# A change to a kernel

A Trainium2 kernel in raw Bass. Each change is traced through the code before it is run; then its result is given, and at the end why.

## The inputs

From the reference program:

~~~python
kernel_name = 'mk_conv_seq_d4_conv_nchw512_r2_6983b7'
~~~

The reference program's inputs, by name, type and shape:

~~~text
x: float32 [8, 256, 32, 32]
L0_conv_w_proj: float32 [256, 768]
L0_conv_b_proj: float32 [768]
L0_conv_w_out: float32 [256, 256]
L0_conv_b_out: float32 [256]
L1_conv_gn_w: float32 [256]
L1_conv_gn_b: float32 [256]
L1_conv_wq: float32 [256, 256]
L1_conv_bq: float32 [256]
L1_conv_wk: float32 [256, 256]
L1_conv_bk: float32 [256]
L1_conv_wv: float32 [256, 256]
L1_conv_bv: float32 [256]
L1_conv_wo: float32 [256, 256]
L1_conv_bo: float32 [256]
L2_conv_f_w: float32 [256, 256]
L2_conv_f_b: float32 [256]
L2_conv_g_w: float32 [256, 256]
L2_conv_g_b: float32 [256]
L2_conv_h_w: float32 [256, 256]
L2_conv_h_b: float32 [256]
L2_conv_o_w: float32 [256, 256]
L2_conv_o_b: float32 [256]
L3_conv_w_qk: float32 [256, 256]
L3_conv_b_qk: float32 [256]
L3_conv_w_v: float32 [256, 256]
L3_conv_b_v: float32 [256]
L3_conv_mix_weight: float32 [2, 32]
L3_conv_w_out: float32 [256, 256]
L3_conv_bn_weight: float32 [256]
L3_conv_bn_bias: float32 [256]
~~~

## The kernel

This version passes the check below. Parts that the changes do not touch are left out, as marked.

~~~python
from contextlib import ExitStack
import concourse.bass as bass
from concourse import mybir
F32 = mybir.dt.float32
F32R = mybir.dt.float32r
ALU = mybir.AluOpType
ACT = mybir.ActivationFunctionType
X = mybir.AxisListType.X
P = 128
B = 8
C = 256
N = 1024
CT = C // P
NT = N // P
# ... lines 15 to 24 left out
UNITS = [(g, half) for g in range(NG) for half in range(2)]
# ... lines 26 to 28 left out
SLOTS = 3
WIN = 16
POOLED = 16
N2 = POOLED * POOLED
# ... lines 33 to 61 left out
def tensor_steps():
    s = []
    for u in UNITS:
# ... lines 65 to 70 left out
        s += [("pv0", *u, NT - 1), ("m0", *next_unit(*u)), ("den0", *u)] if next_unit(*u) else (
# ... lines 72 to 78 stand in the diff
        s += [("m", layer), ("st", layer, 0), ("st", layer, 1)]
        for n in range(2, NT):
            s += [("st", layer, n), ("pv", layer, n - 2)]
# ... lines 82 to 91 stand in the diff
    s = []
# ... lines 93 to 97 left out
            s += [("res_hi", *last_unit(*u))] if last_unit(*u) and jt == 2 else []
# ... lines 99 to 117 stand in the diff
    for u in UNITS:
        last, following = last_unit(*u), next_unit(*u)
# ... lines 120 to 132 left out
    for layer in (1, 2):
# ... lines 134 to 145 left out
        for n in range(NT - 1):
            s += [("rec", layer, 0)] if n == 5 else []
# ... lines 148 to 154 stand in the diff
        s += [("stat", 2, 1, ct) for ct in range(CT)] if layer == 1 else []
# ... lines 156 to 167 stand in the diff
def pool_steps():
    s = []
    for u in UNITS:
        s += [("rows0", *last_unit(*u))] if last_unit(*u) else []
# ... lines 172 to 178 stand in the diff
    if kind in ("s0", "max0"):
# ... lines 180 to 186 stand in the diff
        self.names, self.count, self.place = names, len(names), {n: k + 1 for k, n in enumerate(names)}
        self.head = {n for n in names if of_head(n)}
    def at(self, batch, *name):
        return (batch + (name not in self.head)) * self.count + self.place[name]
    def in_turn(self, turn, *name):
        return (turn + 1) * self.count + self.place[name]
    def start(self, head=True, body=True):
        self.todo = list(self.names)
        self.made = [n for n in self.names if (head if n in self.head else body)]
    def one(self, *name):
        assert self.made.pop(0) == name, name
        steps = self.todo.index(name) + 1
        del self.todo[:steps]
        return steps
def last_readers(name):
    kind, rest = name[0], name[1:]
# ... lines 203 to 209 stand in the diff
        "gn": ("vector", "offset", 1),
# ... lines 211 to 217 stand in the diff
                    L2_h_b, L2_o_w, L2_o_b, L3_w_qk, L3_b_qk, L3_w_v, L3_b_v, L3_mix, L3_w_out,
                    L3_bn_w, L3_bn_b, out):
    tensor, scalar, vector, gps = (Steps(f()) for f in (tensor_steps, scalar_steps, vector_steps, pool_steps))
    tiles = [n for n in tensor.names if not n[0].startswith("pv")]
    place = {n: k for k, n in enumerate(tiles)}
    home, rings = {}, {"whole": 0, "rows": 0, "scores": 0}
    for n in tiles:
        kind, unit, looped = n[0], n[1:3], False
        if kind in ("st0", "den0"):
# ... lines 227 to 229 left out
        elif kind == "m0":
# ... lines 231 to 238 stand in the diff
            home[n] = ((2, 0), (3, 1 - n[2]), (2, 1))[rings[ring] % 3]
# ... lines 240 to 263 left out
    x_v = x.rearrange("b (t p) h w -> b p t (h w)", p=P)
# ... lines 265 to 269 left out
    with ExitStack() as ctx:
# ... lines 271 to 274 left out
        def share(*uses):
            made = {}
            for use in uses[:-1]:
                with ExitStack() as short:
                    for name, shape, dt in use:
                        made[name] = short.enter_context(nc.sbuf_tensor(name, shape, dt))
            for name, shape, dt in uses[-1]:
                made[name] = sb(name, shape, dt)
            return made
# ... lines 284 to 307 left out
        max_in = sb("max_in", [P, N], F32R)
# ... lines 309 to 324 stand in the diff
                       [("qk_r", [P, CT, 2, 2, N], F32R)])
        stage, p0, qk_r, fin_qk = (shared[n] for n in ("stage", "p0", "qk_r", "fin_qk"))
        shared = share([("vh", [P, NT, C], F32R), ("vl", [P, NT, C], F32R), ("ph", [P, 2, N], F32R),
# ... lines 328 to 343 stand in the diff
        pv = ctx.enter_context(nc.psum_tensor("pv", [P, N], F32))
        def where(*name):
            k, half = home[name]
            t = (*tile, pv)[k]
            return t[:] if half is None else t[:, half * HALF:(half + 1) * HALF]
        names = ["bq0", "bk0", "bv0", "bo0", "gnw", "gnb", "bq1", "bk1", "bv1", "bo1", "bq2", "bk2",
                 "bv2", "bo2", "b3", "bnw", "bnb", "bvo0", "bvo1", "bvo2", "scale", "shift", "bnscale", "bnshift"]
        def col(name, ct=None):
            k = 2 * names.index(name)
            return cols[:, k:k + 2] if ct is None else cols[:, k + ct:k + ct + 1]
# ... lines 354 to 360 left out
        kbar, larger, mix_sum, mix_rec, mix_pi = (pairs[:, 22 + 2 * k:24 + 2 * k] for k in range(5))
        logits, mix_e, logits_in = pairs[:, 32:36], pairs[:, 36:40], pairs[:, 40:44]
        win = sb("win", [P, NT * C // WIN])
        win_r = sb("win_r", [P, NT * C // WIN])
# ... lines 365 to 367 left out
        vector_done = sem("vector_done"); pool_done = sem("pool_done")
        w3_kept = sem("w3_kept"); w3_back = sem("w3_back")
        x_loaded = sem("x_loaded"); act_loaded = sem("act_loaded")
# ... lines 371 to 381 left out
        def _(sp):
# ... lines 383 to 406 left out
            def key_ones(g):
                sp.dma_start(stack[IMAX:K0, g, 1].rearrange("p h (a n) -> p (h a) n", n=P).bitcast(F32),
                             ones[0:NMAX, :].rearrange("p (a n) -> p a n", a=1)
                             .broadcast_to((NMAX, G * N // P, P))).then_inc(key_ones_in[g], 16)
            def stack_parts(g):
                parts = qk_r[:, g].rearrange("p t s n -> p (t s) n")
                for h in range(G):
                    for k, pair in enumerate((slice(0, 4, 2), slice(0, 4, 3), slice(1, 3))):
                        sp.dma_start(stack[D * k:D * k + D, g, :, h, :].bitcast(F32),
# ... lines 416 to 429 stand in the diff
                key_ones(0)
                sp.wait_ge(vector_done, vector.at(n, "qk0_lo", 1, 0))
                stack_parts(0)
# ... lines 433 to 439 stand in the diff
                    sp.dma_start(z_dram[n], act[:]).then_inc(z_stored, 16)
                    sp.wait_ge(z_stored, 16 * n)
                sp.dma_start(act[:], x_v[n]).then_inc(act_loaded, 16)
# ... lines 443 to 455 left out
                    sp.wait_ge(tensor_done, tensor.at(B - 1, "smt", 1))
# ... lines 457 to 466 left out
        def _(pool):
# ... lines 468 to 485 left out
            for m, w in ((gn_avg, 8), (heads_mask, D)):
# ... lines 487 to 489 left out
                note(pe.affine_select(out=v, in_=v, compare_op=ALU.is_ge, fill=0.0, base=w - 1,
# ... lines 491 to 499 stand in the diff
                        pe.tensor_tensor(rows0[:], rec0[:].rearrange("p (a n) -> p a n", a=1).broadcast_to((P, HT, P)),
                                         seg_own[:].rearrange("p (t a) -> p t a", a=1).broadcast_to((P, HT, P)), ALU.mult
                                         ).then_inc(pool_done, gps.one("rows0", *last_unit(*u)))
# ... lines 503 to 527 left out
                for k in range(10):
# ... lines 529 to 537 left out
                    for ct in range(CT):
# ... lines 539 to 545 left out
                        pe.tensor_tensor(o, i0, i1, op).then_inc(pool_done, gps.one("pool", k, ct))
                pool.wait_ge(vector_done, vector.at(b, "win_rec", 0))
                w4 = NT * C // WIN // 2
# ... lines 549 to 555 stand in the diff
            ID = ACT.Identity
            def tile_wait(b, *name):
                act_e.wait_ge(tensor_done, tensor.at(b, *name))
                return where(*name)
# ... lines 560 to 587 left out
            sc.activation(b3_parts[:], b3row[:, 0:C], ID).then_inc(setup_scalar, 1)
            act_e.wait_ge(setup_tensor, 12)
            sc.activation(pairs[:, 46:47], ones[:, 0:1], ID).then_inc(scalar_ready, 1)
            def turn(b, first=False, last=False):
                scalar.start(not last, not first)
                def x_hi(k, ct):
# ... lines 594 to 607 stand in the diff
                        act_e.wait_ge(tensor_done, tensor.at(b, "den0", *u))
                    elif adder(*u, max(jt, 1), pair) == "pool":
                        act_e.wait_ge(pool_done, gps.at(b, "add0", *u, max(jt, 1), pair))
# ... lines 611 to 617 left out
                        act_e.wait_ge(tensor_done, tensor.at(b, "pv0", *former[0], former[1]))
# ... lines 619 to 629 left out
                    act_e.wait_ge(tensor_done, tensor.at(b, "pv0", g, half, NT - 1))
# ... lines 631 to 655 left out
                for layer in (1, 2) if not first else ():
# ... lines 657 to 664 left out
                    for t in range(2):
                        for ct in range(CT):
# ... lines 667 to 672 stand in the diff
                    def feat_hi(k):
                        dst = side[:, 0] if layer == 1 else xh
# ... lines 675 to 683 left out
                    def pv_out(half):
# ... lines 685 to 688 left out
                    scale = float(C) ** -0.5 if layer == 1 else 1.0
                    for n in range(NT):
# ... lines 691 to 696 left out
                        scores = tile_wait(b, "st", layer, n)
                        for name in ("exp_hi", "exp") if n < NT - 1 else ("exp", "exp_hi"):
                            dst = ph if name == "exp_hi" else p12
                            sc.activation(dst[:, n % 2, :], scores, ACT.Exp, scale=scale
# ... lines 701 to 707 stand in the diff
                        v_hi(2, 0)
                    feat_hi(1)
                def kt_exp(k):
# ... lines 711 to 719 stand in the diff
                        act_e.wait_ge(x3_stored, 16 * b + 16)
                        act_e.wait_ge(pool_done, gps.at(b, "pool", 9, CT - 1))
                        act_e.wait_ge(vector_done, vector.at(b, "stat", 3, 1, CT - 1))
                    sc.activation((zlast if last else act)[:, ct, :], z, ID
                                  ).then_inc(scalar_done, scalar.one("z_kept", ct))
                head, body = not last, not first
                if first:
# ... lines 727 to 732 stand in the diff
                    if body:
# ... lines 734 to 755 stand in the diff
            with act_e.Fori(0, B - 1) as b:
                turn(b)
            turn(B - 1, last=True)
            act_e.wait_ge(bn_steps, 3)
            sc.activation(y2, veps, ACT.Sqrt).then_inc(bn_steps, 1)
            act_e.wait_ge(bn_steps, 11)
            for b in FIN_ORDER:
# ... lines 763 to 765 left out
                for ct in range(CT):
                    sc.activation(z[:, ct, :], z[:, ct, :], ID, bias=col("bnshift", ct),
                                  scale=col("bnscale", ct)).then_inc(bn_scaled, 1)
        @block.vector
        def _(dve):
            ve = nc.vector
            TT, STT, TS = ve.tensor_tensor, ve.scalar_tensor_tensor, ve.tensor_scalar
# ... lines 773 to 814 left out
            def turn(b, first=False, last=False):
                vector.start(not last, not first)
                def own(*step):
                    dve.wait_ge(vector_done, vector.in_turn(b, *step))
                def batch_of(step):
                    return b + 1 if of_head(step) else b
                def tile_wait(*name):
                    dve.wait_ge(tensor_done, tensor.at(batch_of(name), *name))
                    return where(*name)
                def scalar_wait(*step):
                    dve.wait_ge(scalar_done, scalar.at(batch_of(step), *step))
# ... lines 826 to 832 stand in the diff
                    STT(qk_r[:, g, t, 1, :], tile[slot("qk0", t, g)][:], col(("bq0", "bk0")[t], g),
                        f(qk_r[:, g, t, 0, :]), ALU.add, ALU.subtract).then_inc(vector_done, vector.one("qk0_lo", t, g))
                def max0(g, h, it):
                    t = tile_wait("s0", g, h, it)
# ... lines 837 to 940 left out
                for layer in (1, 2) if not first else ():
# ... lines 942 to 949 left out
                        t = tile_wait("gn")
# ... lines 951 to 953 left out
                        dve.wait_ge(tensor_done, tensor.at(b, "pv_groups"))
# ... lines 955 to 1037 left out
                    for n in range(NT - 1):
# ... lines 1039 to 1045 left out
                        if n == 3:
# ... lines 1047 to 1053 stand in the diff
                    feat_lo(layer + 1, 0)
# ... lines 1055 to 1066 left out
                    t = tile_wait("kt", k)
                    w, wm = kw[:, k * W4:(k + 1) * W4, :], win[:, k * W4:(k + 1) * W4]
                    w_in = t.rearrange("p (w e) -> p w e", e=WIN)
                    ve.tensor_reduce(wm, w_in, X, ALU.max).then_inc(vector_done, vector.one("win_max", k))
                    own("win_max", k)
                    TT(w, w_in, wide(wm), ALU.subtract).then_inc(vector_done, vector.one("kt_sub", k))
                def windows(k):
                    w, ws = kw[:, k * W4:(k + 1) * W4, :], win[:, k * W4:(k + 1) * W4]
                    wr = win_r[:, k * W4:(k + 1) * W4]
                    scalar_wait("kt_exp", k)
                    ve.tensor_reduce(ws, w, X, ALU.add).then_inc(vector_done, vector.one("win_sum", k))
                    own("win_sum", k)
                    ve.reciprocal(wr, ws).then_inc(vector_done, vector.one("win_rec", k))
                def softmax(k):
# ... lines 1081 to 1094 stand in the diff
                        row = slice(2 * b + k, 2 * b + k + 1) if last else bass.ds(2 * b + k, 1)
                        ve.bn_stats(bn_rows[:, ct, row, :], (zlast if last else act)[:, ct, k * HALF:(k + 1) * HALF]
                                    ).then_inc(vector_done, vector.one("z_stat", ct, k))
                head, body = not last, not first
# ... lines 1099 to 1110 left out
                if head:
# ... lines 1112 to 1122 stand in the diff
                       heads_mask[:].rearrange("p (a n) -> p a n", a=1).broadcast_to((P, CT, P)), ALU.mult
# ... lines 1124 to 1132 stand in the diff
                    TT(larger, logits_in[:, 0:2], logits_in[:, 2:4], ALU.max).then_inc(vector_done, vector.one("mix", 1))
                    own("mix", 1)
                    TT(logits[:, 0:2], logits_in[:, 0:2], larger, ALU.subtract).then_inc(vector_done, vector.one("mix", 2))
                    TT(logits[:, 2:4], logits_in[:, 2:4], larger, ALU.subtract).then_inc(vector_done, vector.one("mix", 3))
                    scalar_wait("mix_exp")
                    TT(mix_sum, mix_e[:, 0:2], mix_e[:, 2:4], ALU.add).then_inc(vector_done, vector.one("mix_sum"))
                    own("mix_sum")
                    ve.reciprocal(mix_rec, mix_sum).then_inc(vector_done, vector.one("mix_rec"))
# ... lines 1141 to 1158 stand in the diff
                    max_rows(*UNITS[0])
# ... lines 1160 to 1189 left out
        def _(pe):
            mm = nc.tensor.matmul
            halves = [slice(0, HALF), slice(HALF, N)]
            def three(out, lhs, rhs, first=True, last=True, low=None):
                n = len(lhs[0])
                for m, (a, c) in enumerate(((0, 0), (1, 0), (0, 1))):
                    if c and low:
                        low()
                    for kt_ in range(n):
                        ins = mm(out, lhs[a][kt_], rhs[c][kt_], start=first and kt_ == 0 and m == 0,
                                 stop=last and kt_ == n - 1 and m == 2)
                return ins
# ... lines 1202 to 1240 left out
            def turn(b, first=False, last=False):
# ... lines 1242 to 1244 left out
                def scalar_wait(*step):
                    pe.wait_ge(scalar_done, scalar.at(batch_of(step), *step))
                def vector_wait(*step):
                    pe.wait_ge(vector_done, vector.at(batch_of(step), *step))
                def free(*name, but=None):
                    for engine, count in leavers(b, *name, first=first, last=last):
                        if engine == but:
                            continue
                        pe.wait_ge(scalar_done if engine == "scalar" else vector_done, count)
                    return where(*name)
                kts = range(CT)
                def qk0(t, g):
# ... lines 1257 to 1263 stand in the diff
                        pe.wait_ge(stacked[g][h], 48 * batch_of(("s0", g, h, it)) + 48)
# ... lines 1265 to 1299 left out
                    ins.then_inc(tensor_done, tensor.one("pv0", g, half, jt))
# ... lines 1301 to 1329 left out
                def out0(k):
                    o = free("out0", k)
                    for g, part_w, part in ((0, 0, 0), (0, 1, 0), (0, 0, 1), (1, 0, 0), (1, 1, 0), (1, 0, 1)):
                        if (g, part_w) == (1, 0):
                            if part == 0:
                                scalar_wait("res_hi", 1, k)
                            else:
                                if k == 0:
                                    pe.wait_ge(pool_done, gps.at(b, "res_lo", 1, 0))
                                else:
                                    vector_wait("res_lo", 1, k)
                        for ct in range(CT):
                            ins = mm(o[:, halves[ct]], (wo0h, wo0l)[part_w][:, g, ct * P:(ct + 1) * P],
                                     side[:, part, g, halves[k]], start=(g, part_w, part) == (0, 0, 0),
# ... lines 1344 to 1353 stand in the diff
                    former, following = last_unit(*u), next_unit(*u)
# ... lines 1355 to 1376 left out
                for layer in (1, 2) if not first else ():
# ... lines 1378 to 1383 left out
                           ).then_inc(tensor_done, tensor.one("gn"))
                        vector_wait("gn")
                        mm(o[:, 4:6], gn_avg[:], gsq, start=False, stop=True
                           ).then_inc(tensor_done, tensor.one("pv_groups"))
                    def v_tile(k):
# ... lines 1389 to 1393 left out
                        for q in range(4):
                            j = slice((4 * k + q) * P, (4 * k + q + 1) * P)
                            ins = three(o[:, q * C:(q + 1) * C], [[v[:, kt_, j] for kt_ in kts] for v in feat],
                                        [[w[:, kt_, :] for kt_ in kts] for w in (wh, wl)])
                        ins.then_inc(tensor_done, tensor.one("v", layer, k))
# ... lines 1399 to 1404 stand in the diff
                            o = free("qk", layer, t, ct)
                            for k, s in enumerate(halves):
                                low = None
                                if t == 0 and ct == 0:
                                    scalar_wait("norm_hi", layer, k, CT - 1)
                                    low = lambda: vector_wait("norm_lo", layer, k, CT - 1)
# ... lines 1411 to 1439 left out
                    def values(n):
                        half, jp = divmod(n, 4)
                        scalar_wait("exp_hi", layer, n)
                        vector_wait("exp_lo", layer, n)
                        if n == 4:
# ... lines 1445 to 1450 stand in the diff
                                ins = three(pv[:, halves[ct]], [[v[:, j, ct * P:(ct + 1) * P]] for v in (vh, vl)],
# ... lines 1452 to 1488 left out
                    ins.then_inc(tensor_done, tensor.one("kt", k))
# ... lines 1490 to 1497 left out
                    ins.then_inc(tensor_done, tensor.one("qv"))
# ... lines 1499 to 1509 left out
                    ins.then_inc(tensor_done, tensor.one("mt"))
                def g_tile():
                    vector_wait("kbar")
                    o = free("g")
                    for ct in range(CT):
                        mm(o[:, ct * C:(ct + 1) * C], mtm[:, ct, :], wo3[:, ct, :], start=True, stop=True)
                    mm(o[:, HALF:HALF + 2], mix_own[:], kbar, start=True, stop=True)
                    mm(o[:, HALF + 2:HALF + 4], mix_other[:], kbar, start=True, stop=True
                       ).then_inc(tensor_done, tensor.one("g"))
                def smt_tile(ct):
                    if ct == 0:
                        pe.wait_ge(pool_done, gps.at(b, "sm", 0))
                        vector_wait("sm", 1)
                    o = free("smt", ct)
                    for nt in range(NT):
                        ins = nc.tensor.transpose(o[:, nt * P:(nt + 1) * P], kt[:, nt, ct * P:(ct + 1) * P], ident[:])
# ... lines 1526 to 1549 stand in the diff
                    kt_tile(1)
                    qv_tile()
                if head:
# ... lines 1553 to 1569 stand in the diff
                    m0(*UNITS[0])
# ... lines 1571 to 1595 left out
~~~

## The check

Each version is built for the chip and then run in the instruction-level simulator with its race detector on. The run must end, and the outputs must be finite and agree with the reference within bounds. A version can fail by a data race, a semaphore race, a deadlock, NaN or inf, wrong values, a read of memory that it has not written, or a refusal by the build. The simulator fills memory that was never written with NaN and refuses most reads of bytes that still belong to an earlier tile.

## Change 1, to the kernel above

~~~diff
--- before.py
+++ after.py
@@ -72,7 +72,7 @@
             [("den0", *u), ("pv0", *u, NT - 1)])
     s += [("ex0", *UNITS[-1]), ("out0", 1)]
     for layer in (1, 2):
-        s += [("gn",), ("pv_groups",)] if layer == 1 else [("v", 2, 0)]
+        s += [("gn",), ("pv_groups",)] if layer == 1 else [("v", 2, 0), ("v0", 0), ("v0", 1)]
         s += [("qk", layer, t, ct) for t in range(2) for ct in range(CT)]
         s += [("v", 1, 0)] if layer == 1 else []
         s += [("s", layer, it) for it in range(NT)] + [("v", layer, 1)]
@@ -82,10 +82,9 @@
             s += [("den", layer, 0)] if n == 5 else []
         s += [("pv", layer, NT - 2)]
         s += [("den", layer, 1), ("pv", layer, NT - 1)]
-    s += [("kt", 0), ("qk0", 0, 0), ("qk0", 1, 0), ("kt", 1), ("qv",), ("qk0", 0, 1), ("mt",), ("qk0", 1, 1), ("g",)]
+    s += [("kt", 0), ("qk0", 0, 0), ("qk0", 1, 0), ("kt", 1), ("qv",), ("qk0", 0, 1), ("mt",)]
     for k in range(G * HT):
-        s += {0: [("smt", 0)], 2: [("smt", 1)], 4: [("z", 0)], 6: [("z", 1)], 8: [("v0", 0)], 10: [("v0", 1)],
-              12: [("v0", 2)], 14: [("v0", 3)]}.get(k, [])
+        s += {2: [("g",), ("qk0", 1, 1), ("smt", 0)], 4: [("smt", 1)], 6: [("z", 0)], 9: [("z", 1)]}.get(k, [])
         s += [("s0", *rows_of(UNITS[0], k))]
     return s + [("m0", *UNITS[0])]
 def scalar_steps():
@@ -99,19 +98,21 @@
     s += [("pv0_out", *UNITS[-1]), ("res_hi", *UNITS[-1])]
     for layer in (1, 2):
         s += [("std", layer)] + [("norm_hi", layer, k, ct) for k in range(2) for ct in range(CT)]
-        s += [("qk_hi", layer, t, ct) for t in range(2) for ct in range(CT)]
+        for t in range(2):
+            for ct in range(CT):
+                s += [("qk_hi", layer, t, ct)] + ([("v0_kept", ct)] if (layer, t) == (2, 0) else [])
         s += [("v_hi", 1, 0)] if layer == 1 else []
         s += [("v_hi", layer, 1), ("exp_table", layer)]
         for n in range(NT - 1):
             s += [("exp_hi", layer, n), ("exp", layer, n)]
             s += [("pv_out", layer, 0)] if n == NT // 2 else []
-            s += [("x_hi", n // 2, n % 2)] if layer == 2 and n < 4 else []
+            s += [("x_hi", n // 2, n % 2)] if layer == 1 and n < 4 else []
         s += [("feat_hi", layer + 1, 0, ct) for ct in range(CT)] + [("exp", layer, NT - 1), ("exp_hi", layer, NT - 1)]
         s += [("pv_out", layer, 1)] + ([("v_hi", 2, 0)] if layer == 1 else [])
         s += [("feat_hi", layer + 1, 1, ct) for ct in range(CT)]
-    s += [("qk0_hi", 0, 0), ("kt_exp", 0), ("qk0_hi", 1, 0), ("kt_exp", 1), ("qk0_hi", 0, 1), ("qk0_hi", 1, 1)]
-    s += [("mix_exp",), ("g_hi", 0), ("g_hi", 1), ("smt_hi", 0), ("smt_hi", 1), ("z_kept", 0), ("z_kept", 1)]
-    s += [("v0_kept", k) for k in range(4)]
+    s += [("qk0_hi", 0, 0), ("kt_exp", 0), ("qk0_hi", 1, 0), ("kt_exp", 1), ("qk0_hi", 0, 1), ("qk0_full", 0)]
+    s += [("mix_exp",), ("g_kept", 0), ("g_kept", 1), ("qk0_hi", 1, 1), ("qk0_full", 1)]
+    s += [("smt_kept", 0), ("smt_kept", 1), ("z_kept", 0), ("z_kept", 1)]
     return s + [("max_cols", *UNITS[0], t) for t in range(HT)]
 def vector_steps():
     s = []
@@ -148,7 +149,7 @@
             s += [("out", layer, 0), ("x", layer, 0, 0), ("x", layer, 0, 1)] if n == 6 else []
             s += [("exp_lo", layer, n)] + ([("add", layer, n)] if n % 4 else [])
             s += [("fold", layer)] if n == 3 else []
-            s += [("x_lo", n // 2, n % 2)] if layer == 2 and n < 4 else []
+            s += [("x_lo", n // 2, n % 2)] if layer == 1 and n < 4 else []
         s += [("stat", layer + 1, 0, ct) for ct in range(CT)] + [("feat_lo", layer + 1, 0, ct) for ct in range(CT)]
         s += [("add", layer, NT - 1), ("exp_lo", layer, NT - 1)]
         s += [("rec", layer, 1), ("out", layer, 1), ("x", layer, 1, 0), ("x", layer, 1, 1)]
@@ -156,12 +157,11 @@
     s += [("feat_lo", 3, 1, ct) for ct in range(CT)]
     s += [("win_max", 0), ("kt_sub", 0)] + [("qk0_lo", 0, 0)]
     s += [("stat", 3, 1, ct) for ct in range(CT)] + [("mv", 3, 0), ("mv", 3, 1), ("qk0_lo", 1, 0)]
-    s += [("win_max", 1), ("kt_sub", 1), ("qv_in",), ("win_sum", 0), ("win_rec", 0), ("win_sum", 1), ("win_rec", 1)]
-    s += [("mt_in",), ("kbar",), ("sm", 1), ("qk0_lo", 0, 1)] + [("mix", k) for k in range(4)] + [("mix_sum",), ("mix_rec",), ("mix_pi",), ("qk0_lo", 1, 1)]
-    s += [("smt_lo", 0), ("g_lo", 0), ("g_lo", 1)]
+    s += [("win_max", 1), ("kt_sub", 1), ("win_sum", 0), ("win_rec", 0), ("qv_in",), ("win_sum", 1), ("win_rec", 1)]
+    s += [("mt_in",), ("kbar",), ("sm", 1)]
     for k in range(G * HT):
-        s += {2: [("smt_lo", 1)], 8: [("z_stat", 0, 0), ("z_stat", 0, 1)],
-              11: [("z_stat", 1, 0), ("z_stat", 1, 1)]}.get(k, [])
+        s += [("mix", n) for n in range(4)] + [("mix_sum",), ("mix_rec",), ("mix_pi",)] if k == 2 else []
+        s += {10: [("z_stat", 0, 0), ("z_stat", 0, 1)], 13: [("z_stat", 1, 0), ("z_stat", 1, 1)]}.get(k, [])
         s += [("max0", *rows_of(UNITS[0], k))]
     s += [(n, *UNITS[0]) for n in ("neg_hi", "neg_copy", "neg_lo")]
     return s + [("max_rows", *UNITS[0], h) for h in range(G // 2)]
@@ -172,7 +172,7 @@
         for jt in range(1, summed(*u)):
             s += [("add0", *u, jt, pair) for pair in range(2) if adder(*u, jt, pair) == "pool"]
             s += [("res_lo", *last_unit(*u))] if last_unit(*u) and jt == 2 else []
-    s += [("pool", k, ct) for k in range(10) for ct in range(CT)] + [("sm", 0)]
+    s += [("pool", k, ct) for k in range(10) for ct in range(CT)] + [("sm", 0), ("qk0_lo", 0, 1), ("qk0_lo", 1, 1)]
     return s
 def of_head(name):
     kind, unit = name[0], name[1:3]
@@ -180,7 +180,7 @@
         return name[1] == 0 and name[3] < HT
     if kind in ("m0", "neg_hi", "neg_copy", "neg_lo", "max_rows", "max_cols"):
         return unit == UNITS[0]
-    return kind in ("qk0", "v0", "qk0_hi", "v0_kept", "qk0_lo", "x_hi", "x_lo")
+    return kind in ("qk0", "v0", "qk0_hi", "qk0_full", "v0_kept", "qk0_lo", "x_hi", "x_lo")
 class Steps:
     def __init__(self, names):
         assert len(set(names)) == len(names)
@@ -203,7 +203,7 @@
     if kind == "m0":
         return ("vector", "max_rows", *rest, G // 2 - 1), ("scalar", "max_cols", *rest, HT - 1)
     return ({
-        "qk0": ("vector", "qk0_lo", *rest), "v0": ("scalar", "v0_kept", *rest),
+        "qk0": ("vector", "qk0_lo", *rest) if rest[-1:] == (0,) else ("scalar", "qk0_full", *rest[:1]), "v0": ("scalar", "v0_kept", *rest),
         "s0": ("vector", "max0", *rest),
         "st0": ("scalar", "exp0", *rest), "den0": ("vector", "rec0", *rest),
         "ex0": ("vector", "res", *rest), "out0": ("vector", "x1", *rest, CT - 1),
@@ -211,7 +211,7 @@
         "qk": ("vector", "qk_lo", *rest), "s": ("vector", "max", *rest), "v": ("vector", "v_lo", *rest),
         "m": ("vector", "max_in", *rest), "st": ("scalar", "exp" if rest[-1:] != (NT - 1,) else "exp_hi", *rest), "den": ("vector", "out", *rest),
         "kt": ("vector", "kt_sub", *rest), "qv": ("vector", "qv_in"), "mt": ("vector", "kbar"),
-        "g": ("vector", "g_lo", CT - 1), "smt": ("vector", "smt_lo", *rest), "z": ("scalar", "z_kept", *rest),
+        "g": ("scalar", "g_kept", CT - 1), "smt": ("scalar", "smt_kept", *rest), "z": ("scalar", "z_kept", *rest),
     }[kind],)
 def conv_seq_kernel(nc, x, L0_w_proj, L0_b_proj, L0_w_out, L0_b_out, L1_gn_w, L1_gn_b, L1_wq, L1_bq,
                     L1_wk, L1_bk, L1_wv, L1_bv, L1_wo, L1_bo, L2_f_w, L2_f_b, L2_g_w, L2_g_b, L2_h_w,
@@ -231,8 +231,8 @@
             looped = unit != UNITS[0]
         elif kind == "ex0":
             looped = next_unit(*unit) not in (None, UNITS[-1])
-        if kind in ("qv", "mt", "g", "z", "v0"):
-            home[n] = (SLOTS, n[1] % 2 if kind == "v0" else None)
+        if kind in ("qv", "mt", "g", "z") or n == ("v0", 0):
+            home[n] = (SLOTS, None)
             continue
         ring = ("scores" if kind in ("st0", "den0") else "rows") if looped else "whole"
         if ring == "scores":
@@ -309,16 +309,21 @@
         bn_rows = sb("bn_rows", [P, CT, 2 * B, 6])
         rec0 = sb("rec0", [P, P])
         act = sb("act", [P, CT, N])
-        shared = share([("raw", [P, N], F32)], [("gh", [P, CT, C], F32R), ("gl", [P, CT, C], F32R)])
-        raw, gh, gl = shared["raw"], shared["gh"], shared["gl"]
+        shared = share([("g_pi", [P, CT, C], F32)], [("raw", [P, N], F32)])
+        raw, g_pi = shared["raw"], shared["g_pi"]
         shared = share([("x_in", [P, CT, N], F32)], [("v0", [P, NT, C], F32)])
         x_in, v0 = shared["x_in"], shared["v0"]
         shared = share([("xh", [P, CT, N], F32R), ("xl", [P, CT, N], F32R)],
+                       [("smt", [P, CT, N], F32), ("qk_full", [P, 2, N], F32)],
                        [("fin_split", [P, 2, CT, N], F32)], [("acc0", [P, 2, 2, N], F32)])
-        xh, xl, acc0, fin_split = (shared[n] for n in ("xh", "xl", "acc0", "fin_split"))
+        xh, xl, acc0, fin_split, smt, qk_full = (
+            shared[n] for n in ("xh", "xl", "acc0", "fin_split", "smt", "qk_full"))
         shared = share([("side_front", [P, 3 * N + HALF], F32), ("rows0", [P, HT, P], F32)],
+                       [("w3f", [P, CT, 2 * C], F32), ("wo3", [P, CT, C], F32), ("xp", [P, CT, N2], F32),
+                        ("row_sum", [P, CT, 32, POOLED], F32), ("qv", [P, 2, 2 * C], F32)],
                        [("fin_side", [P, 2, CT, N], F32)], [("side", [P, 2, CT, N], F32R)])
-        side, rows0, fin_side = shared["side"], shared["rows0"], shared["fin_side"]
+        side, rows0, fin_side, w3f, wo3, xp, row_sum, qv = (
+            shared[n] for n in ("side", "rows0", "fin_side", "w3f", "wo3", "xp", "row_sum", "qv"))
         shared = share([("stage", [P, 32 * C], F32)],
                        [("p0", [P, DEPTH, 2, N], F32)],
                        [("fin_qk", [P, 2, 2, CT, N], F32)],
@@ -328,16 +333,14 @@
                         ("pl", [P, 2, N], F32R), ("p12", [P, 2, N], F32), ("tmp", [P, N], F32),
                         ("acc", [P, N], F32)],
                        [("before_kt", [P, 8 * N], F32), ("kt", [P, NT, C], F32), ("mtm", [P, CT, P], F32),
-                        ("gap", [P, 2 * N - CT * P], F32), ("w3f", [P, CT, 2 * C], F32), ("wo3", [P, CT, C], F32),
-                        ("xp", [P, CT, N2], F32), ("row_sum", [P, CT, 32, POOLED], F32), ("qv", [P, 2, 2 * C], F32)],
+                        ("gap", [P, 2 * N - CT * P], F32), ("x0", [P, 2, CT, N], F32R)],
                        [("zlast", [P, CT, N], F32), ("before_fin", [P, 2 * N], F32), ("fin_rest", [P, 3, 2, CT, N], F32)],
                        [("stack", [P, NG, 2, G, N], F32R)])
         vh, vl, ph, pl, p12, tmp, acc = (shared[n] for n in ("vh", "vl", "ph", "pl", "p12", "tmp", "acc"))
-        kt, zlast, qv, xp, row_sum, mtm, w3f, wo3 = (
-            shared[n] for n in ("kt", "zlast", "qv", "xp", "row_sum", "mtm", "w3f", "wo3"))
+        kt, zlast, mtm, x0 = (shared[n] for n in ("kt", "zlast", "mtm", "x0"))
         fin_rest, stack = shared["fin_rest"], shared["stack"]
-        fin = [(v[:, 0], v[:, 1]) for v in (fin_qk[:, 0], fin_qk[:, 1], fin_side, fin_rest[:, 0],
-                                            fin_rest[:, 1], fin_rest[:, 2], fin_split)]
+        fin = [(v[:, 0], v[:, 1]) for v in (fin_qk[:, 0], fin_qk[:, 1], fin_rest[:, 2], fin_rest[:, 0],
+                                            fin_rest[:, 1], fin_side, fin_split)]
         fin.append((zlast[:], act[:]))
         FIN_ORDER = [B - 1, *range(B - 1)]
         tile = [ctx.enter_context(nc.psum_tensor(f"tile{k}", [P, N], F32)) for k in range(SLOTS)]
@@ -416,14 +419,16 @@
                                      parts[D * h:D * h + D, pair, :].bitcast(F32)).then_inc(stacked[g][h], 16)
             def turn(n, first=False, last=False):
                 batch = n - 1
+                if not first and not last:
+                    sp.wait_ge(tensor_done, tensor.at(batch, "pv0", *UNITS[-1], NT - 1))
+                    sp.dma_start(x_in[:], x_v[n]).then_inc(x_loaded, 16)
                 if not first:
-                    sp.wait_ge(tensor_done, tensor.at(batch, "pv0", *UNITS[-1], NT - 1))
+                    sp.wait_ge(tensor_done, tensor.at(batch, "v", 2, 1))
                     sp.dma_start(w3f[:], w3f_dram).then_inc(w3_back, 16)
                     sp.dma_start(wo3[:], wo3_dram).then_inc(w3_back, 16)
                 if last:
                     return
                 if not first:
-                    sp.dma_start(x_in[:], x_v[n]).then_inc(x_loaded, 16)
                     sp.wait_ge(vector_done, vector.at(batch, "x", 2, 1, 1))
                     sp.dma_start(x3_dram[n], act[:]).then_inc(x3_stored, 16)
                     sp.wait_ge(tensor_done, tensor.at(batch, "pv", 2, NT - 1))
@@ -433,7 +438,7 @@
                 if not first:
                     sp.wait_ge(tensor_done, tensor.at(batch, "smt", 1))
                 key_ones(1)
-                sp.wait_ge(vector_done, vector.at(n, "qk0_lo", 1, 1))
+                sp.wait_ge(pool_done, gps.at(n, "qk0_lo", 1, 1))
                 stack_parts(1)
                 if not first:
                     sp.wait_ge(vector_done, vector.at(batch, "z_stat", CT - 1, 1))
@@ -491,9 +496,16 @@
                                       pattern=[[w, P // w], [0, w]], channel_multiplier=-1))
             note(pe.memset(segment[:], 0.0))
             note(pe.memset(segment[:, D - SEG:D], 1.0))
-            pe.memset(win_r[:, 0:1], 1.0).then_inc(pool_done, gps.count)
-            with pool.Fori(0, B) as b:
-                gps.start()
+            def turn(b, first=False, last=False):
+                gps.start(not last, not first)
+                def qk0_lo(t):
+                    pool.wait_ge(scalar_done, scalar.at(b + 1, "qk0_full", t))
+                    pe.tensor_tensor(qk_r[:, 1, t, 1, :], qk_full[:, t, :], qk_r[:, 1, t, 0, :].bitcast(F32), ALU.subtract
+                                     ).then_inc(pool_done, gps.one("qk0_lo", t, 1))
+                if first:
+                    qk0_lo(0)
+                    qk0_lo(1)
+                    return
                 for u in UNITS:
                     if last_unit(*u):
                         pool.wait_ge(vector_done, vector.at(b, "rec0", *last_unit(*u)))
@@ -549,7 +561,14 @@
                 w = kt[:, 0:NT // 2, :].rearrange("p t (w e) -> p (t w) e", e=WIN)
                 pe.tensor_tensor(w, w, win_r[:, 0:w4].rearrange("p (w a) -> p w a", a=1).broadcast_to((P, w4, WIN)),
                                  ALU.mult).then_inc(pool_done, gps.one("sm", 0))
+                if not last:
+                    qk0_lo(0)
+                    qk0_lo(1)
                 assert not gps.made
+            turn(-1, first=True)
+            with pool.Fori(0, B - 1) as b:
+                turn(b)
+            turn(B - 1, last=True)
         @block.scalar
         def _(act_e):
             sc = nc.scalar
@@ -594,14 +613,17 @@
                     if (k, ct) == (0, 0):
                         act_e.wait_ge(x_loaded, 16 * (b + 1) + 16)
                     s = slice(k * HALF, (k + 1) * HALF)
-                    sc.activation(side[:, 0, ct, s], x_in[:, ct, s], ID).then_inc(scalar_done, scalar.one("x_hi", k, ct))
+                    sc.activation(x0[:, 0, ct, s], x_in[:, ct, s], ID).then_inc(scalar_done, scalar.one("x_hi", k, ct))
                 def qk0_hi(t, g):
                     sc.activation(qk_r[:, g, t, 0, :], tile_wait(b + 1, "qk0", t, g), ID, bias=col(("bq0", "bk0")[t], g)
                                   ).then_inc(scalar_done, scalar.one("qk0_hi", t, g))
+                def qk0_full(t):
+                    sc.activation(qk_full[:, t, :], where("qk0", t, 1), ID, bias=col(("bq0", "bk0")[t], 1)
+                                  ).then_inc(scalar_done, scalar.one("qk0_full", t))
                 def v0_kept(k):
                     if k == 0:
                         act_e.wait_ge(vector_done, vector.at(b + 1, "x_lo", 1, CT - 1))
-                    sc.activation(v0[:, 2 * k:2 * k + 2, :].rearrange("p t n -> p (t n)"),
+                    sc.activation(v0[:, 4 * k:4 * k + 4, :].rearrange("p t n -> p (t n)"),
                                   tile_wait(b + 1, "v0", k), ID).then_inc(scalar_done, scalar.one("v0_kept", k))
                 def kept(u, jt, pair):
                     if jt >= summed(*u):
@@ -667,6 +689,8 @@
                             sc.activation(qk_r[:, ct, t, 0, :], tile_wait(b, "qk", layer, t, ct), ID,
                                           bias=col(f"b{'qk'[t]}{layer}", ct)
                                           ).then_inc(scalar_done, scalar.one("qk_hi", layer, t, ct))
+                            if (layer, t) == (2, 0) and not last:
+                                v0_kept(ct)
                     def v_hi(l, k):
                         sc.activation(vh[:, 4 * k:4 * k + 4, :].rearrange("p t n -> p (t n)"),
                                       tile_wait(b, "v", l, k), ID).then_inc(scalar_done, scalar.one("v_hi", l, k))
@@ -701,7 +725,7 @@
                                           ).then_inc(scalar_done, scalar.one(name, layer, n))
                         if n == NT // 2:
                             pv_out(0)
-                        if layer == 2 and n < 4 and not last:
+                        if layer == 1 and n < 4 and not last:
                             x_hi(n // 2, n % 2)
                     pv_out(1)
                     if layer == 1:
@@ -711,9 +735,9 @@
                     act_e.wait_ge(vector_done, vector.at(b, "kt_sub", k))
                     v = kt[:, 4 * k:4 * k + 4, :].rearrange("p t n -> p (t n)")
                     sc.activation(v, v, ACT.Exp).then_inc(scalar_done, scalar.one("kt_exp", k))
-                def smt_hi(ct):
-                    sc.activation(xh[:, ct, :], tile_wait(b, "smt", ct), ID
-                                  ).then_inc(scalar_done, scalar.one("smt_hi", ct))
+                def smt_kept(ct):
+                    sc.activation(smt[:, ct, :], tile_wait(b, "smt", ct), ID
+                                  ).then_inc(scalar_done, scalar.one("smt_kept", ct))
                 def z_kept(ct):
                     z = tile_wait(b, "z", ct)
                     if ct == 0 and not last:
@@ -727,6 +751,8 @@
                     for k in range(2):
                         for ct in range(CT):
                             x_hi(k, ct)
+                    v0_kept(0)
+                    v0_kept(1)
                 for t in range(2):
                     if head:
                         qk0_hi(t, 0)
@@ -734,22 +760,24 @@
                         kt_exp(t)
                 if head:
                     qk0_hi(0, 1)
-                    qk0_hi(1, 1)
+                    qk0_full(0)
                 if body:
                     act_e.wait_ge(vector_done, vector.at(b, "mix", 3))
                     sc.activation(mix_e, logits, ACT.Exp).then_inc(scalar_done, scalar.one("mix_exp"))
                     act_e.wait_ge(vector_done, vector.at(b, "mix_pi"))
                     gt = tile_wait(b, "g")
                     for ct in range(CT):
-                        sc.activation(gh[:, ct, :], gt[:, ct * C:(ct + 1) * C], ID, scale=mix_pi[:, ct:ct + 1]
-                                      ).then_inc(scalar_done, scalar.one("g_hi", ct))
-                    smt_hi(0)
-                    smt_hi(1)
+                        sc.activation(g_pi[:, ct, :], gt[:, ct * C:(ct + 1) * C], ID, scale=mix_pi[:, ct:ct + 1]
+                                      ).then_inc(scalar_done, scalar.one("g_kept", ct))
+                if head:
+                    qk0_hi(1, 1)
+                    qk0_full(1)
+                if body:
+                    smt_kept(0)
+                    smt_kept(1)
                     z_kept(0)
                     z_kept(1)
                 if head:
-                    for k in range(4):
-                        v0_kept(k)
                     max_cols(b + 1, *UNITS[0])
                 assert not scalar.made
             turn(-1, first=True)
@@ -826,7 +854,7 @@
                 def x_lo(k, ct):
                     scalar_wait("x_hi", k, ct)
                     s = slice(k * HALF, (k + 1) * HALF)
-                    TT(side[:, 1, ct, s], x_in[:, ct, s], f(side[:, 0, ct, s]), ALU.subtract
+                    TT(x0[:, 1, ct, s], x_in[:, ct, s], f(x0[:, 0, ct, s]), ALU.subtract
                        ).then_inc(vector_done, vector.one("x_lo", k, ct))
                 def qk0_lo(t, g):
                     scalar_wait("qk0_hi", t, g)
@@ -1047,7 +1075,7 @@
                             own("add", layer, 3)
                             TT(acc[:, 0:HALF], acc[:, 0:HALF], acc[:, HALF:], ALU.add
                                ).then_inc(vector_done, vector.one("fold", layer))
-                        if layer == 2 and n < 4 and not last:
+                        if layer == 1 and n < 4 and not last:
                             x_lo(n // 2, n % 2)
                     own("x", layer, 0, 1)
                     statistics(layer + 1, 0)
@@ -1081,14 +1109,6 @@
                     w, wr = kw[:, k * W4:(k + 1) * W4, :], win_r[:, k * W4:(k + 1) * W4]
                     own("win_rec", k)
                     TT(w, w, wide(wr), ALU.mult).then_inc(vector_done, vector.one("sm", k))
-                def smt_lo(ct):
-                    scalar_wait("smt_hi", ct)
-                    TT(xl[:, ct, :], where("smt", ct), f(xh[:, ct, :]), ALU.subtract
-                       ).then_inc(vector_done, vector.one("smt_lo", ct))
-                def g_lo(ct):
-                    scalar_wait("g_hi", CT - 1)
-                    STT(gl[:, ct, :], where("g")[:, ct * C:(ct + 1) * C], mix_pi[:, ct:ct + 1], f(gh[:, ct, :]),
-                        ALU.mult, ALU.subtract).then_inc(vector_done, vector.one("g_lo", ct))
                 def z_stat(ct):
                     scalar_wait("z_kept", ct)
                     for k in range(2):
@@ -1112,11 +1132,11 @@
                     qk0_lo(1, 0)
                 if body:
                     window_maxima(1)
+                    windows(0)
                     t = tile_wait("qv")
                     TT(qv[:], t.rearrange("p (t n) -> p t n", t=2),
                        b3row[:].rearrange("p (a n) -> p a n", a=1).broadcast_to((P, 2, 2 * C)), ALU.add
                        ).then_inc(vector_done, vector.one("qv_in"))
-                    windows(0)
                     windows(1)
                     t = tile_wait("mt")
                     TT(mtm[:], t[:, 0:CT * P].rearrange("p (t n) -> p t n", t=CT),
@@ -1124,9 +1144,7 @@
                        ).then_inc(vector_done, vector.one("mt_in"))
                     TT(kbar, t[:, HALF:HALF + CT], col("b3"), ALU.add).then_inc(vector_done, vector.one("kbar"))
                     softmax(1)
-                if head:
-                    qk0_lo(0, 1)
-                if body:
+                def mixing():
                     t = tile_wait("g")
                     ve.tensor_copy(logits_in, t[:, HALF:HALF + 4]).then_inc(vector_done, vector.one("mix", 0))
                     own("mix", 0)
@@ -1141,18 +1159,11 @@
                     own("mix_rec")
                     STT(mix_pi, mix_e[:, 0:2], float(D) ** -0.5, mix_rec, ALU.mult, ALU.mult
                         ).then_inc(vector_done, vector.one("mix_pi"))
-                    own("mix_pi")
-                if head:
-                    qk0_lo(1, 1)
-                if body:
-                    smt_lo(0)
-                    g_lo(0)
-                    g_lo(1)
                 for k in range(G * HT):
                     if body and k == 2:
-                        smt_lo(1)
-                    if body and k in (8, 11):
-                        z_stat((k - 8) // 3)
+                        mixing()
+                    if body and k in (10, 13):
+                        z_stat((k - 10) // 3)
                     if head:
                         max0(*rows_of(UNITS[0], k))
                 if head:
@@ -1257,7 +1268,7 @@
                     o = free("qk0", t, g)
                     for s in halves:
                         ins = three(o[:, s], [[w[:, kt_, t, g * P:(g + 1) * P] for kt_ in kts] for w in (w0h, w0l)],
-                                    [[side[:, part, kt_, s] for kt_ in kts] for part in range(2)])
+                                    [[x0[:, part, kt_, s] for kt_ in kts] for part in range(2)])
                     ins.then_inc(tensor_done, tensor.one("qk0", t, g))
                 def s0(g, h, it):
                     if it == 0 or it == HT:
@@ -1344,10 +1355,14 @@
                                      stop=(g, part) == (1, 1))
                     ins.then_inc(tensor_done, tensor.one("out0", k))
                 def v0_tile(k):
+                    if k == 0:
+                        vector_wait("x_lo", 1, CT - 1)
+                        if not first:
+                            scalar_wait("pv_out", 1, 1)
                     o = free("v0", k)
-                    for q in range(2):
-                        i = slice((2 * k + q) * P, (2 * k + q + 1) * P)
-                        ins = three(o[:, q * C:(q + 1) * C], [[side[:, part, kt_, i] for kt_ in kts] for part in range(2)],
+                    for q in range(4):
+                        i = slice((4 * k + q) * P, (4 * k + q + 1) * P)
+                        ins = three(o[:, q * C:(q + 1) * C], [[x0[:, part, kt_, i] for kt_ in kts] for part in range(2)],
                                     [[w[:, kt_, 2, :] for kt_ in kts] for w in (w0h, w0l)])
                     ins.then_inc(tensor_done, tensor.one("v0", k))
                 for u in UNITS if not first else ():
@@ -1399,6 +1414,9 @@
                     if layer == 2:
                         vector_wait("feat_lo", 2, 0, CT - 1)
                         v_tile(0)
+                        if not last:
+                            v0_tile(0)
+                            v0_tile(1)
                     for t in range(2):
                         wh, wl = wqk[layer, "qk"[t], "h"], wqk[layer, "qk"[t], "l"]
                         for ct in range(CT):
@@ -1445,6 +1463,8 @@
                             scalar_wait("pv_out", layer, 0)
                         if n == 0:
                             vector_wait("v_lo", layer, 1)
+                            if layer == 2 and not last:
+                                scalar_wait("v0_kept", 0)
                         for q in range(2):
                             j = 2 * jp + q
                             for ct in range(CT):
@@ -1526,24 +1546,20 @@
                     ins.then_inc(tensor_done, tensor.one("smt", ct))
                 def z_tile(ct):
                     o = free("z", ct)
-                    for kt_, part_g, part in ((0, 0, 0), (0, 1, 0), (0, 0, 1), (1, 0, 0), (1, 1, 0), (1, 0, 1)):
-                        if ct == 0 and (part_g, part) == (1, 0) and kt_ == 0:
-                            vector_wait("g_lo", 1)
-                        elif ct == 0 and (kt_, part_g, part) == (1, 0, 0):
-                            scalar_wait("smt_hi", 1)
-                        elif ct == 0 and (kt_, part) == (1, 1):
-                            vector_wait("smt_lo", 1)
-                        elif ct == 0 and (kt_, part_g, part) == (0, 0, 0):
-                            scalar_wait("smt_hi", 0)
+                    for kt_ in kts:
+                        if ct == 0:
+                            scalar_wait("smt_kept", kt_)
                         for s in halves:
-                            ins = mm(o[:, s], (gh, gl)[part_g][:, kt_, ct * P:(ct + 1) * P], (xh, xl)[part][:, kt_, s],
-                                     start=(kt_, part_g, part) == (0, 0, 0), stop=(kt_, part) == (1, 1))
+                            ins = mm(o[:, s], g_pi[:, kt_, ct * P:(ct + 1) * P], smt[:, kt_, s],
+                                     start=kt_ == 0, stop=kt_ == CT - 1)
                     ins.then_inc(tensor_done, tensor.one("z", ct))
                 head, body = not last, not first
+                if first:
+                    v0_tile(0)
+                    v0_tile(1)
                 if body:
                     kt_tile(0)
                 if head:
-                    vector_wait("x_lo", 1, CT - 1)
                     qk0(0, 0)
                     qk0(1, 0)
                 if body:
@@ -1553,17 +1569,15 @@
                     qk0(0, 1)
                 if body:
                     mt_tile()
-                if head:
-                    qk0(1, 1)
-                if body:
-                    g_tile()
                 for k in range(G * HT):
-                    if body and k in (0, 2):
-                        smt_tile(k // 2)
-                    if body and k in (4, 6):
-                        z_tile((k - 4) // 2)
-                    if head and k in (8, 10, 12, 14):
-                        v0_tile((k - 8) // 2)
+                    if body and k == 2:
+                        g_tile()
+                    if head and k == 2:
+                        qk0(1, 1)
+                    if body and k in (2, 4):
+                        smt_tile(k // 2 - 1)
+                    if body and k in (6, 9):
+                        z_tile(k // 3 - 2)
                     if head:
                         s0(*rows_of(UNITS[0], k))
                 if head:
~~~

### Trace

1. Hunks in order.
- Tensor steps: `v0` goes from four tiles to two, moved beside `("v", 2, 0)`. `g`, `qk0 1 1`, `smt` and `z` move among the `s0` rows.
- Scalar steps: `v0_kept` moves into layer 2's `qk_hi`, `x_hi` to layer 1. `qk0_full`, `g_kept` and `smt_kept` are new.
- Vector steps: `x_lo` moves to layer 1, `smt_lo`/`g_lo` go, `mix` moves to k=2.
- Pool steps: `qk0_lo t 1` is added. `of_head` and `last_readers` follow.
- PSUM home: `v0 0` sits in all of `pv`, `v0 1` in the ring.
- SBUF: `g_pi` under `raw`; `smt`/`qk_full` under `xh`/`xl`/`acc0`; `w3f`, `wo3`, `xp`, `row_sum`, `qv` under `side`; `x0` in the region of `stack`. Two entries of `fin` swap.
- SP: the x load and `w3f` load split; `stack_parts(1)` waits on `pool_done`.
- Pool: turns -1..B-1 replace the loop.
- Scalar, vector and tensor bodies follow the lists; `qk0` and `v0_tile` read `x0`, not `side`.

2. Pool counts. The old `win_r` memset brought `pool_done` to `gps.count`. Does the new prologue reach that value? `turn(-1, first=True)` makes only `qk0_lo 0 1` and `qk0_lo 1 1`. `one` adds the index in `todo` plus 1, so skipped body names are included, and the last name brings the sum to `count`. `at(b, body)` is `(b + 1) * count + place`, and `at(0, "qk0_lo", 1, 1)` is `count`. The count is kept.

3. `qk0_full` and its reader. Scalar runs `qk0_hi(0, 1)`, which waits for the tile, then `qk0_full(0)` from the same tile. Pool waits `scalar.at(b + 1, "qk0_full", t)`, a later count of the same engine, so `qk_r[:, 1, t, 0]` and `qk_full` are both finished. All Pool operands are in SBUF, as Pool requires. The PSUM leaver for `qk0 t 1` becomes `qk0_full`, the tile's last reader. Closed.

4. `v0` over `x_in`. Both are 2048 floats in one place. `v0_kept(0)` waits `x_lo 1 CT-1` of batch b+1, and each `x_lo` waits its `x_hi`, so `x_in` is fully read first. The reload of `x_in` waits for `pv0 ... NT - 1`, the last reader of the older `v0`. In PSUM, `v0_tile(0)` waits `pv_out 1 1` before taking `pv`, and `values(0)` of layer 2 waits `v0_kept 0`. Closed by those lines.

5. `w3f` under `side`. The sizes are 1024 + 512 + 512 + 1024 + 1024 = 4096 floats, equal to `side`. The load now waits `tensor.at(batch, "v", 2, 1)`. On the tensor queue, `v 2 1` follows `qk` and `s` of layer 2. The Trainium skill's TensorE page states that matmuls start and complete in program order, so the layer 2 feature reads of `side`, by `v 2 0` and `v 2 1`, are over.

6. `smt`/`qk_full` over `xh`/`xl`. `qk_full` starts at float 2048, where `xl` begins. `qk0_full(0)` follows the wait for `qk0 0 1`, which the tensor queue issues after `kt 0`, `kt 1` and `qv`, so matmul reads of `xl` in those tiles have ended. Which half of `acc0` the next turn's first adds write is in left-out lines; no verdict is taken from them.

7. z in plain fp32. `mm(o[:, s], g_pi[...], smt[...])` has both operands F32, as the existing `mtm` × `wo3` product does. `z_tile(0)` waits `smt_kept 0`, then `smt_kept 1`. `g_kept` is earlier than both on the scalar queue, so `g_pi` is written.

8. `x0` in the stack region. Offsets in floats: `before_kt` 8192, `kt` 2048 (to 10240), `mtm` 256 (to 10496), `gap` 2048 - 256 = 1792 (to 12288), then `x0` 4096, covering 12288..16383. `stack` is `[P, NG, 2, G, N]`. `stack_parts` takes `parts[D * h:D * h + D]` for h in range(G) from a 128-partition tile, and three slots of D rows plus ones rows must fit in 128 partitions. D = 32, G = 4, NG = 2 fits and gives 16384 floats, the same total as the other uses. Then `stack[:, 1, 1]` begins at 8192 + 4096 = 12288. This is exactly `x0`.

9. Who writes `stack[:, 1, 1]` while `x0` is still needed? Two writers exist: `key_ones(1)`, a DMA to `stack[IMAX:K0, g, 1]`, and `stack_parts(1)`. The latter waits `gps.at(n, "qk0_lo", 1, 1)`, which follows `qk0_full(1)` and hence `qk0(1, 1)`, the last reader of `x0`; `v0` is earlier on the queue. That writer is ordered.

10. `key_ones(1)` in a middle turn. SP waits `tensor.at(batch, "smt", 1)`. The tensor queue at k == 2 issues `g_tile`, `qk0(1, 1)`, `smt_tile(0)`, and at k == 4 `smt_tile(1)`. So `smt 1` done implies `qk0(1, 1)` done, and `x0` is free. Closed for n ≥ 1.

11. `key_ones(1)` in the first turn. The `smt` wait is under `if not first:`, so SP runs `key_ones(0)`, `sp.wait_ge(vector_done, vector.at(n, "qk0_lo", 1, 0))`, `stack_parts(0)`, then `key_ones(1)` at once. The last wait reached is the vector's `qk0_lo(1, 0)`, which proves only that `qk0(1, 0)` has finished. The first turn's tensor order is `v0 0`, `v0 1`, `qk0 0 0`, `qk0 1 0`, `qk0 0 1`, then `qk0 1 1` at k == 2. Both of the last two still read `x0[:, part, kt_, s]` on all 128 partitions, rows IMAX..K0 included. Before the change these tiles read `side`, outside the stack region, so the missing first-turn wait was harmless.

12. Could anything else order them? DMA issue on SP does not wait for tensor work; `key_ones_in[1]` and `stacked` are consumed by the tensor queue later, for the opposite direction. `qk0(0, 1)` waits on `free` only, and nothing SP waits for follows it. The write of ones and the matmul reads of the same bytes are therefore unordered. With other values of G, such as 8, `stack[:, 0, 1]` would span 8192..16383, and `key_ones(0)`, with no wait at all in the first turn, would meet `x0` even sooner.

13. The `fin` swap. Entry 5 becomes `fin_side`, which now holds the `w3f`/`xp`/`qv` bytes that `fin_rest[:, 2]` held. Entry 2 takes the `x0` bytes, and `x0` itself is not used in the last turn. Consistent.

14. Weighing. The counts, the `x_in`/`v0` overlap and the `w3f` move close. The first-turn `key_ones(1)` write over `x0` is ordered by no printed wait on any schedule, and it occurs early in the run, before any output. The forecast is a data race reported between the SP DMA into `stack` and the `qk0` matmul reads of `x0`; damaged values would be only a consequence.

Verdict before the run: it fails with a data race (chance of passing: 7 in 100).

### Result

The version failed with a data race.

~~~text
RaceCondition: Single-core race (core 0)
WRITE(stack) without proper synchronization with prior op READ(x0) which is PE instruction #147, but this WRITE is only synchronized with PE instructions through #128. The current op is SDMA packets on HWDGE queue of SP (qSPDynamicHW) engines 0,1,2,3,4,5,6,7,8,9,10,11,12,13,14,15 (#61 on engine 0).
Prior Instruction I-4465 :  PE Matmult out=[dt.float32@tile2_set:[[1024, 128], [1, 512]]] in=[dt.float32r@x0_set:[[4096, 128], [1, 512]], dt.float32r@w0l_set+384:[[1536, 128], [1, 128]]] start_tensor_calc=False stop_tensor_calc=False tile_size=(128, 128) tile_position=(0, 0) 
Current Instruction I-117 :  SP DMACopy out=[dt.float32@stack_set+1585152:[[16384, 16], [128, 32], [1, 128]]] in=[dt.float32@ones_set:[[128, 16], [0, 32], [1, 128]]] queue=qSPDynamicHW mode=Copy oob_is_err=True cce_op=AluOpType.bypass single_packet=False ant_dge_precooked=False  update:S[key_ones_in1]+=16
~~~

## Trying a fix

Step 11 found this fault. The write is `key_ones(1)`: offset 1585152 is partition 96, float 12288, where `x0` begins. The prior read, PE #147 with `w0l_set+384`, is in `qk0(1, 1)`; the wait on `qk0_lo 1 0` orders it only after #128. The existing Pool wait supplies the missing order if placed before it.

~~~diff
--- before.py
+++ after.py
@@ -438,6 +438,6 @@
                 if not first:
                     sp.wait_ge(tensor_done, tensor.at(batch, "smt", 1))
+                sp.wait_ge(pool_done, gps.at(n, "qk0_lo", 1, 1))
                 key_ones(1)
-                sp.wait_ge(pool_done, gps.at(n, "qk0_lo", 1, 1))
                 stack_parts(1)
                 if not first:
~~~

Pool's `qk0_lo 1 1` follows `qk0_full 1`, which follows the last `x0` matmul, so both unordered reads precede the ones in every turn. No count or size changes, and nothing before that Pool step waits for `key_ones_in[1]` as this `key_ones(1)` raises it, so no cycle is expected. The main risk is a hidden second fault, such as an early add into `acc0` over `qk_full`, whose lines are left out. Chance of passing: 66 in 100.

The patched version passed the check.

The check passed, so the moved Pool wait cures the race; the patched version was not run on a chip. It also orders later turns' ones after the Pool step, where `smt 1` already sufficed. The forecast's "nothing before that Pool step waits for `key_ones_in[1]`" guesses at left-out lines; the passing run shows only that no deadlock arose.

## Why change 1 failed

The rule that decides the case is that an overwrite must be ordered after every earlier reader of its bytes; between an SP DMA and the tensor queue, with no barrier between them, only a semaphore wait, direct or through a chain of waits, gives that order. The layout and the message show that it was broken here. Before the change the first turn had the same unguarded `key_ones(1)`, but `qk0` then read `side`, outside this region. A chip could be harmed too: the Trainium skill's DMA page gives a DMA no ordering beyond its issuer's waits, so ones could replace `x0` rows (not run).

The trace in hindsight. Steps 8 and 11 decided it: the layout arithmetic that puts `x0` on `stack[:, 1, 1]`, and the first turn, where the `smt` wait is skipped. The message bears both out.

One phrase of step 8 is false: 16384 floats is not the total of every other use of the region, since the use from `vh` to `acc` sums to 12288 and ends where `x0` begins. The uses with `kt` and `zlast` do reach 16384, so the placement of `x0` stands.

Step 8 inferred D = 32, G = 4 and NG = 2, whose definitions are in left-out lines. The message settles G = 4 through its 32 × 128 run and agrees with the 16384-float row; step 12's G = 8 case is thereby excluded. Step 6 left the half of `acc0` written by the next turn's adds open. The patched version keeps that layout unchanged, and the check found no fault there.

To carry over. When a change moves an operand into memory shared with another buffer, list every writer of that buffer and test its waits in the first turn separately, since a wait under `if not first:` protects only the later turns.
